# A change to a kernel

A Trainium2 kernel in raw Bass. Each change is traced through the code before it is run; then its result is given, and at the end why.

## The inputs

The reference program's inputs, by name, type and shape:

~~~text
x: float32 [8, 1024, 128]
adj: int32 [8, 1024, 1024]
L0_gnn_W: float32 [256, 128]
L0_gnn_b: float32 [128]
L1_gnn_Wqkv: float32 [384, 128]
L1_gnn_bqkv: float32 [384]
L1_gnn_Wo: float32 [128, 128]
L1_gnn_bo: float32 [128]
L1_gnn_ln1_g: float32 [128]
L1_gnn_ln1_b: float32 [128]
L1_gnn_W1: float32 [512, 128]
L1_gnn_b1: float32 [512]
L1_gnn_W2: float32 [128, 512]
L1_gnn_b2: float32 [128]
L1_gnn_ln2_g: float32 [128]
L1_gnn_ln2_b: float32 [128]
~~~

## The kernel

This version passes the check below. Parts that the changes do not touch are left out, as marked.

~~~python
import concourse.bass as bass
from concourse import mybir
from contextlib import ExitStack
fp32 = mybir.dt.float32
bf16 = mybir.dt.bfloat16
fp16 = mybir.dt.float16
i32 = mybir.dt.int32
ALU = mybir.AluOpType
ACT = mybir.ActivationFunctionType
AX = mybir.AxisListType
B, N, C = 8, 1024, 128
P = 128
T = N // P
HALF = N // 2
TH = T // 2
S = 25
LW = 32
DEST, COUNT = 25, 26
HEADS, D = 8, 16
DFF = 4 * C
FC = DFF // P
EPS = 1e-5
SCALE = 1.0 / D ** 0.5
MASKED = -float(2 ** 100)
GROUP = 4
SPAN = P // GROUP
VW = D + 1
UNITS = 4
STEPS = UNITS * T
SAFE = 60.0 / SCALE
CHUNKS = 8
CW = N // CHUNKS
MAGIC = float(0x5F3759DF)
NA = 13
BASE = [16, 11, 10, 9, 8, 7, 6, 5]
CUTS = [[18, 20, S], [12, S], [11, S], [10, S], [9, S], [8, S], [7, S], [6, S]]
L0B, BO, B12, BV = range(4)
G2, B2R = range(2)
PROJECTIONS = [(0, 0, 0), (1, 0, 0), (1, 0, 1), (0, 1, 0), (1, 1, 0), (1, 1, 1), (0, 0, 1), (0, 1, 1)]
FAR_AT = {0: [(0, 0), (1, 1)], 1: [(2, 0)], 2: [(3, 1), (4, 0)], 4: [(5, 1)], 5: [(6, 2)], 6: [(7, 2)]}
NEAR_AT = {17: [(0, 2), (1, 0)], 20: [(2, 2)], 21: [(3, 2)], 23: [(4, 2)], 24: [(5, 2), (6, 0)], 25: [(7, 2)]}
HID_AT = {9: [(0, 0), (1, 1)], 10: [(2, 0), (3, 1)], 13: [(4, 1), (5, 2)], 14: [(6, 1), (7, 2)]}
FFN_AT = {11: (0, 0), 12: (0, 1), 15: (1, 0), 16: (1, 1)}
PROJ_AT = {26: [(0, 0), (1, 1)], 27: [(2, 0), (3, 1)], 28: [(4, 2), (5, 0)], 29: [(6, 1), (7, 2)]}
MASK_AT = {7: 0, 9: 1, 11: 2, 13: 3, 15: 4, 17: 5, 19: 6, 21: 7}
AGGS = 4
class Chain:
    def __init__(self, eng, sem):
        self.eng, self.sem, self.n = eng, sem, 0
    def step(self, ins):
        ins.then_inc(self.sem, 1)
        self.n += 1
    def settle(self):
        self.eng.wait_ge(self.sem, self.n)
    def link(self, ins):
        self.step(ins)
        self.settle()
def program(nc, x, adj, L0_W, L0_b, Wqkv, bqkv, Wo, bo, ln1_g, ln1_b, W1, b1, W2, b2, ln2_g, ln2_b, out):
    h_rows = nc.dram_tensor("h_rows", [B * (N + 1), C], fp32).ap()
    lists = [nc.dram_tensor("neighbour_lists%d" % k, [N, LW], i32).ap() for k in range(2)]
    pooled = [nc.dram_tensor("pooled_rows%d" % k, [N, C], fp32).ap() for k in range(2)]
    ctx = ExitStack()
    with ctx:
        def sb(name, shape, dt=fp32):
            return ctx.enter_context(nc.sbuf_tensor(name, shape, dt))
        def sem(name):
            return ctx.enter_context(nc.semaphore(name))
        identf = sb("identf", [P, P])
        identb = sb("identb", [P, P], bf16)
        negident = sb("negident", [P, P], bf16)
        before = sb("before", [P, P], bf16)
# ... lines 72 to 126 left out
        y2 = h2T[:, :].rearrange("p (t c) -> p t c", t=T)
        q_near = sb("q_near", [P, 2, HALF])
        q_far = sb("q_far", [P, 2, 2, HALF])
        k_g0 = sb("k_g0", [P, N])
        k_g1 = sb("k_g1", [P, 2, N])
        va = sb("va", [P, 2, GROUP, T, VW])
        v_rows = sb("v_rows", [P, HEADS, T, VW])
        m1 = sb("m1", [P, T, N], bf16)
        barred = sb("barred", [P, T, N], bf16)
        probs = sb("probs", [P, 2, GROUP, HALF])
        ctx_raw = sb("ctx_raw", [P, HALF])
        rden = sb("rden", [P, TH, GROUP])
        ctxn = sb("ctxn", [P, T, C])
# ... lines 140 to 152 left out
        sc = ctx.enter_context(nc.psum_tensor("sc", [P, 4, HALF], fp32))
        cb = ctx.enter_context(nc.psum_tensor("cb", [P, HALF], fp32))
        m = ctx.enter_context(nc.psum_tensor("m", [P, 3, HALF], fp32))
# ... lines 156 to 211 left out
        s_far_counts = sem("far_counts")
        s_far_ready = sem("far_ready")
        s_near_counts = sem("near_counts")
        s_near_ready = sem("near_ready")
        s_scores = sem("scores")
# ... lines 217 to 235 left out
        ADJ = [s_adj_in0, s_adj_in1]
        VA = [s_va_in0, s_va_in1]
        VA_LOADS = 16 * (2 * GROUP - 1)
        W_LOADS = 16 * (1 + 3 + 1 + FC + 1 + 2 + 5 + 2 * 2 * GROUP + FC + 2)
        def live(g):
            return 0 <= g < B
        def rows_of(t):
            return t.rearrange("(t p) c -> p t c", p=P)
        def graph(t, g):
            return rows_of(t[g, :, :])
        def table(g):
            return h_rows[g * (N + 1):g * (N + 1) + N, :]
        def keys_of(g, f, kt):
            cols = slice(kt * P, (kt + 1) * P)
            return k_g1[:, f % 2, cols] if g else k_g0[:, cols]
        def queries_of(g, f, qh):
            return q_far[:, f % 2, g, :] if qh else q_near[:, g, :]
        def projected(j, f):
            a, g, h = PROJECTIONS[j]
            if a == 0:
                return queries_of(g, f, h)
            cols = slice(h * HALF, (h + 1) * HALF)
            return k_g1[:, f % 2, cols] if g else k_g0[:, cols]
        def slots_of(t, i, lo, hi):
            spans = []
            if lo < NA:
                spans.append(nba[:, i % 2, lo:min(hi, NA), :])
            if hi > NA:
                spans.append(nbb[:, max(lo, NA) - NA:hi - NA, :])
            return spans
        with nc.Block() as block:
            @block.sync
            def _(sp):
# ... lines 269 to 292 left out
                def load_list_tile(l, t):
                    i = l * T + t
                    if i >= 2:
                        sp.wait_ge(s_adj_used, i - 1)
                    sp.dma_start(adj_t[:, t % 2, :], adj[l, t * P:(t + 1) * P, :]).then_inc(ADJ[t % 2], 16)
# ... lines 298 to 308 left out
                def turn_values(f, hg):
                    sp.wait_ge(s_v_sb, 2 * f + 2)
                    if f:
                        sp.wait_ge(s_pv, STEPS * f - (0 if hg else T))
                    for a in range(GROUP):
                        at = a * SPAN
# ... lines 315 to 318 left out
                def sent(f):
                    for k in range(AGGS):
                        sp.wait_ge(s_pooled_out[k], 16 * T // AGGS * f)
                def store_half(p, h):
                    sp.wait_ge(s_out_ready, 2 * p + h + 1)
                    k = slice(h * TH, (h + 1) * TH)
                    sp.dma_start(graph(out, p)[:, k, :], y2[:, k, :]).then_inc(s_out_stored, 16)
                def load_x1_half(f, h):
                    k = slice(h * TH, (h + 1) * TH)
                    sp.dma_start(x1[:, f % 2, k, :], graph(x, f)[:, k, :]).then_inc(s_x1_in, 16)
# ... lines 329 to 403 left out
                def load_lists(r):
                    pool.wait_ge(s_lists_out, 16 * T * (r + 1))
                    k = r % 2
                    pool.dma_start(lsorted[:, k, :, :], rows_of(lists[k])).then_inc(s_lists_in, 16)
                def scatter_lists(r):
                    pool.wait_ge(s_ranks, 2 * (r + 1))
                    k = r % 2
                    for t in range(T):
                        pool.indirect_dma_start(out=lists[k][:, :], out_offset=bass.IndirectOffsetOnAxis(ap=rank_i[:, t:t + 1], axis=0),
                                                in_=lst[:, t, :], in_offset=None).then_inc(s_lists_out, 16)
                def send(f, t):
                    pool.wait_ge(s_pooled, f * T + t + 1)
                    k = f % 2
                    pool.indirect_dma_start(out=pooled[k][:, :], out_offset=bass.IndirectOffsetOnAxis(ap=lsorted[:, k, t, DEST:DEST + 1], axis=0),
                                            in_=agg[:, t % AGGS, :], in_offset=None).then_inc(s_pooled_out[t % AGGS], 16)
# ... lines 419 to 430 left out
                    def further(lo, cuts):
                        with pool.If(n > lo):
                            gather(lo, cuts[0], s_more[f][t])
                            if len(cuts) > 1:
                                further(cuts[0], cuts[1:])
# ... lines 436 to 466 left out
            def _(dve):
                ch = Chain(dve, s_chain)
                def moments(src, st, mv, tiles=(0, T)):
                    for t in range(*tiles):
                        ch.step(nc.vector.bn_stats(st[:, t, :], src(t)))
                    ch.settle()
                    for t in range(*tiles):
                        ch.step(nc.vector.bn_aggr(mv[:, t, :], st[:, t, :]))
                    ch.settle()
                def inverse_roots(mv, w, tiles=(0, T)):
                    k = slice(*tiles)
                    mv, w = mv[:, k, :], w[:, :, k]
# ... lines 479 to 492 left out
                def setup():
                    nc.vector.memset(lst[:, :, :], 0)
                    nc.vector.memset(cb[:, :], 0.0).then_inc(s_setup_dve, 1)
                    dve.wait_ge(s_setup, 2)
                    nc.vector.tensor_copy(prio[:, :], adj_m[:, :])
                    nc.vector.tensor_copy(level[:, :], level_i[:, :]).then_inc(s_setup_dve, 1)
                    dve.wait_ge(s_setup_dve, 2)
                def bias_tiles():
                    dve.wait_ge(s_w_in, W_LOADS)
                    dve.wait_ge(s_setup, 3)
                    ch.link(nc.vector.tensor_tensor(stage_rows[:, B12, :], stage_rows[:, B12, :], stage_b2, ALU.add))
                    ch.link(nc.vector.tensor_copy(stage_part[:, 0, :, :], stage_rows))
                    ch.link(nc.vector.tensor_copy(bias_t[0:1, :, :], stage_part[0:1, 0, :, :]))
                    ch.link(nc.vector.tensor_tensor(stage_rows, stage_rows, stage_part[:, 0, :, :], ALU.subtract))
                    ch.link(nc.vector.tensor_copy(stage_part[:, 1, :, :], stage_rows))
                    ch.link(nc.vector.tensor_copy(bias_t[32:33, :, :], stage_part[32:33, 1, :, :]))
                    ch.link(nc.vector.tensor_tensor(bias_t[64:65, :, :], stage_rows[64:65, :, :], stage_part[64:65, 1, :, :], ALU.subtract))
                    ch.link(nc.vector.tensor_scalar(diag1[:, :], identf[:, :], g1c[:, 0:1], None, ALU.mult))
                    dve.wait_ge(s_b1_ready, 1)
                    nc.vector.tensor_tensor(b1c[:, :], b1c[:, :], m[:, 0, 0:FC], ALU.add).then_inc(s_bias_ready, 1)
                def list_tile(l, t):
                    dve.wait_ge(ADJ[t % 2], 16 * (TH * l + t // 2 + 1))
                    nc.vector.scalar_tensor_tensor(out=keys[:, t, :], in0=adj_t[:, t % 2, :], scalar=0.0, in1=prio[:, :],
                                                   op0=ALU.not_equal, op1=ALU.mult).then_inc(s_adj_used, 1)
                    dve.wait_ge(s_adj_used, l * T + t + 1)
                    for c in range(CHUNKS):
                        ch.step(nc.vector.max(cand[:, t, 8 * c:8 * c + 8], keys[:, t, c * CW:(c + 1) * CW]))
                def merge_pair(t0):
                    pair = (t0, t0 + 1)
                    done = dict.fromkeys(pair, ch.n)
                    for k in range(4):
                        for t in pair:
                            dve.wait_ge(s_chain, done[t])
                            src = left[:, t % 2, :] if k else cand[:, t, :]
                            ch.step(nc.vector.max(vals[:, t, 8 * k:8 * k + 8], src))
                            done[t] = ch.n
                        if k < 3:
                            for t in pair:
                                dve.wait_ge(s_chain, done[t])
                                src = left[:, t % 2, :] if k else cand[:, t, :]
                                ch.step(nc.vector.match_replace(out=left[:, t % 2, :], in_to_replace=vals[:, t, 8 * k:8 * k + 8], in_values=src, imm_value=0.0))
                                done[t] = ch.n
                    ch.settle()
                def find_crowded():
                    eighth = cand[:, :, :].rearrange("p t (c k) -> p t c k", k=8)[:, :, :, 7]
                    ch.link(nc.vector.tensor_reduce(full[:, 1:1 + T], eighth, AX.X, ALU.max))
                    nc.vector.tensor_reduce(full[:, 0:1], full[:, 1:1 + T], AX.X, ALU.max).then_inc(s_full_ready, 1)
# ... lines 540 to 556 left out
                def make_lists(r):
                    ch.link(nc.vector.tensor_scalar(rprod[:, :, 0:S], vals[:, :, 0:S], 0.0, None, ALU.is_gt))
                    ch.link(nc.vector.tensor_reduce(cnt[:, :], rprod[:, :, 0:S], AX.X, ALU.add))
                    levels = level[:, :].rearrange("p (a v) -> p a v", a=1).to_broadcast([P, T, COUNT])
                    counts = cnt[:, :].rearrange("p (t a) -> p t a", a=1).to_broadcast([P, T, COUNT])
                    ch.step(nc.vector.tensor_tensor(above[:, :, :], counts, levels, ALU.is_gt))
                    ch.link(nc.vector.tensor_tensor(onehot[:, :, :], counts, levels, ALU.is_equal))
                    ch.link(nc.vector.tensor_reduce(rprod[:, 0, :], above[:, :, :].rearrange("p t v -> p v t"), AX.X, ALU.add))
                    nc.vector.tensor_copy(abovesum[:, :], rprod[:, 0, :]).then_inc(s_rank_in, 1)
                    if r:
                        dve.wait_ge(s_lists_out, 16 * T * r)
                    ch.step(nc.vector.tensor_scalar(lst[:, :, 0:S], vals[:, :, 0:S], -1.0, float(N + r * (N + 1)), ALU.mult, ALU.add))
                    ch.step(nc.vector.tensor_copy(lst[:, :, DEST:DEST + 1], node_i[:, :].rearrange("p (t a) -> p t a", a=1)))
                    nc.vector.tensor_copy(lst[:, :, COUNT:COUNT + 1], cnt[:, :].rearrange("p (t a) -> p t a", a=1)).then_inc(s_ranks, 1)
                def list_ranks(r):
                    dve.wait_ge(s_rank_counts, r + 1)
                    dve.wait_ge(s_ranks, 2 * r + 1)
                    ch.settle()
                    ch.link(nc.vector.tensor_tensor(rprod[:, :, :], m[:, 2, 0:T * COUNT].rearrange("p (t v) -> p t v", t=T), onehot[:, :, :], ALU.mult))
                    ch.link(nc.vector.tensor_reduce(cnt[:, :], rprod[:, :, :], AX.X, ALU.add))
                    nc.vector.tensor_copy(rank_i[:, :], cnt[:, :]).then_inc(s_ranks, 1)
                def pool_tile(f, t):
                    i = f * T + t
                    a = agg[:, t % AGGS, :]
                    if t == 0:
                        dve.wait_ge(s_lists_in, 16 * (f + 1))
                    n = dve.value_load(lsorted[0:1, f % 2, t, COUNT:COUNT + 1], min_val=0, max_val=S)
                    if i >= AGGS:
                        dve.wait_ge(s_pooled_out[t % AGGS], 16 * (i // AGGS))
                    dve.wait_ge(s_pool[t], 16 * BASE[t] * (f + 1))
                    def fold(v):
                        ch.link(nc.vector.tensor_reduce(aggx[:, :], v.rearrange("p k c -> p c k"), AX.X, ALU.max))
                        ch.link(nc.vector.tensor_tensor(a, a, aggx[:, :], ALU.max))
                    def further(level):
                        lo, hi = BASE[t], CUTS[t][level]
                        at = ch.n
                        if level + 1 < len(CUTS[t]):
                            with dve.If(n > hi):
                                further(level + 1)
                            many, ch.n = ch.n - at, at
                            with dve.Else():
                                dve.wait_ge(s_more[f][t], 16 * (hi - lo))
                                for v in slots_of(t, i, lo, hi):
                                    fold(v)
                                if many > ch.n - at:
                                    dve.sem_inc(s_chain, many - (ch.n - at))
                            ch.n = at + many
                        else:
                            dve.wait_ge(s_more[f][t], 16 * (hi - lo))
                            for v in slots_of(t, i, lo, hi):
                                fold(v)
                    first, *rest = slots_of(t, i, 0, BASE[t])
                    ch.link(nc.vector.tensor_reduce(a, first.rearrange("p k c -> p c k"), AX.X, ALU.max))
                    for v in rest:
                        fold(v)
                    at = ch.n
                    with dve.If(n > BASE[t]):
                        further(0)
                    with dve.Else():
                        dve.sem_inc(s_chain, ch.n - at)
                    ch.settle()
                    dve.sem_inc(s_pooled, 1)
                def context(g, u):
                    qh, hg = divmod(u, 2)
                    dve.wait_ge(s_ctx_rows, UNITS * g + u + 1)
                    c = m[:, 2, :].rearrange("p (t g d) -> p t g d", t=TH, g=GROUP)
                    ch.link(nc.vector.reciprocal(rden[:, :, :], c[:, :, :, D]))
                    rd = rden[:, :, :].rearrange("p t (g a) -> p t g a", a=1).to_broadcast([P, TH, GROUP, D])
                    o = ctxn[:, qh * TH:(qh + 1) * TH, hg * GROUP * D:(hg + 1) * GROUP * D].rearrange("p t (g d) -> p t g d", d=D)
                    nc.vector.tensor_tensor(o, c[:, :, :, 0:D], rd, ALU.mult).then_inc(s_ctxn, 1)
                def residual(p):
                    for h in range(2):
                        dve.wait_ge(s_proj_ready, 2 * p + h + 1)
                        k = slice(h * TH, (h + 1) * TH)
                        nc.vector.scalar_tensor_tensor(out=y[:, k, :], in0=h2[:, p % 2, k, :], scalar=0.0,
                                                       in1=m[:, h, :].rearrange("p (t c) -> p t c", t=TH), op0=ALU.max, op1=ALU.add).then_inc(s_y_ready, 1)
                    dve.wait_ge(s_y_ready, 2 * p + 2)
                    moments(lambda t: y[:, t, :], st3, mv3)
                    ch.link(inverse_roots(mv3, nw3))
                    for t in range(T):
                        nc.vector.tensor_scalar(y[:, t, :], y[:, t, :], nw3[:, 4, t:t + 1], nw3[:, 3, t:t + 1], ALU.mult, ALU.add).then_inc(s_n_ready, 1)
                def finish(p, h):
                    tiles = (h * TH, (h + 1) * TH)
                    k = slice(*tiles)
                    def ffn(t):
                        return m[:, h, t % TH * C:(t % TH + 1) * C]
                    dve.wait_ge(s_ffn_ready, 2 * p + h + 1)
                    moments(ffn, st4, mv4, tiles)
                    ch.link(inverse_roots(mv4, nw4, tiles))
                    dve.wait_ge(s_qk_ready, 8 * min(p + 2, B))
                    if p:
                        dve.wait_ge(s_out_stored, 32 * p)
                    for t in range(*tiles):
                        nc.vector.tensor_scalar(y2[:, t, :], ffn(t), nw4[:, 4, t:t + 1], nw4[:, 3, t:t + 1], ALU.mult, ALU.add).then_inc(s_ffn_used, 1)
                    dve.wait_ge(s_ffn_used, T * p + (h + 1) * TH)
                    ch.link(nc.vector.tensor_tensor(y2[:, k, :], y2[:, k, :], rows[:, G2:G2 + 1, :].to_broadcast([P, TH, C]), ALU.mult))
                    dve.wait_ge(s_x1b, p + 1)
                    nc.vector.tensor_tensor(y2[:, k, :], y2[:, k, :], x1[:, p % 2, k, :], ALU.add).then_inc(s_out_ready, 1)
                def linear(f):
                    dve.wait_ge(s_x1_in, 32 * (f + 1))
                    for h in range(2):
                        dve.wait_ge(s_lin_ready, 2 * f + h + 1)
                        v = x1[:, f % 2, h * TH:(h + 1) * TH, :]
                        nc.vector.scalar_tensor_tensor(out=v, in0=m[:, h, :].rearrange("p (t c) -> p t c", t=TH), scalar=0.0, in1=v,
                                                       op0=ALU.max, op1=ALU.add).then_inc(s_lin_used, 1)
                    dve.wait_ge(s_lin_used, 2 * f + 2)
                    moments(lambda t: x1[:, f % 2, t, :], st2, mv2)
                    ch.link(inverse_roots(mv2, nw2))
                    for h in range(2):
                        for t in range(h * TH, (h + 1) * TH):
                            last = nc.vector.tensor_scalar(h2[:, f % 2, t, :], x1[:, f % 2, t, :], nw2[:, 4, t:t + 1], nw2[:, 3, t:t + 1], ALU.mult, ALU.add)
                        last.then_inc(s_h2_ready, 1)
                def largest(f):
                    def amax_of(j, a, g, v):
                        ch.step(nc.vector.tensor_reduce(amax[:, a, g, j:j + 1], v, AX.X, ALU.max, apply_absolute_value=True))
                    dve.wait_ge(s_qk_sb, 8 * f + 3)
                    amax_of(0, 0, 0, q_near[:, 0, :])
                    amax_of(0, 1, 0, k_g0[:, 0:HALF])
                    amax_of(1, 1, 0, k_g0[:, HALF:N])
                    dve.wait_ge(s_qk_sb, 8 * f + 6)
                    amax_of(0, 0, 1, q_near[:, 1, :])
                    amax_of(0, 1, 1, k_g1[:, f % 2, 0:HALF])
                    amax_of(1, 1, 1, k_g1[:, f % 2, HALF:N])
                def largest_rest(f):
                    def amax_of(j, a, g, v):
                        ch.step(nc.vector.tensor_reduce(amax[:, a, g, j:j + 1], v, AX.X, ALU.max, apply_absolute_value=True))
                    dve.wait_ge(s_qk_sb, 8 * f + 8)
                    amax_of(1, 0, 0, q_far[:, f % 2, 0, :])
                    amax_of(1, 0, 1, q_far[:, f % 2, 1, :])
                    ch.settle()
                    ch.link(nc.vector.tensor_reduce(pmax[:, :, :], amax[:, :, :, :], AX.X, ALU.max))
                    nc.vector.tensor_tensor(prod[:, :], pmax[:, 0, :], pmax[:, 1, :], ALU.mult).then_inc(s_prod_ready, 1)
                    dve.wait_ge(s_flag_row, f + 1)
                    ch.link(nc.vector.tensor_reduce(nflag[0:1, :], m[0:1, 2, 0:HEADS], AX.X, ALU.max))
                    nc.vector.tensor_scalar(nflag_i[0:1, f % 2:f % 2 + 1], nflag[0:1, :], SAFE, None, ALU.is_gt).then_inc(s_nflag, 1)
                def wide_maxima(g, qh):
                    dve.wait_ge(s_nflag, g + 1)
                    wide = dve.value_load(nflag_i[0:1, g % 2:g % 2 + 1], min_val=0, max_val=1)
                    count = HEADS * TH
                    at = (2 * g + qh) * count
                    with dve.If(wide > 0):
                        for i in range(count):
                            dve.wait_ge(s_gscores, at + i + 1)
                            nc.vector.tensor_reduce(shift[:, i:i + 1], sc[:, 2 * (i % 2):2 * (i % 2) + 2, :].rearrange("p a n -> p (a n)"),
                                                    AX.X, ALU.max).then_inc(s_gmax, 1)
                        dve.wait_ge(s_gmax, at + count)
                        nc.vector.tensor_scalar(shift[:, :], shift[:, :], -1.0, None, ALU.mult).then_inc(s_gshift, 1)
                        dve.wait_ge(s_gshift_row, 2 * g + qh + 1)
                        nc.vector.tensor_copy(shf[:, :], sc[0:count, 0, 0:P]).then_inc(s_gshift, 1)
                    with dve.Else():
                        dve.sem_inc(s_gmax, count)
                        dve.sem_inc(s_gshift, 2)
                setup()
                for s in range(-3, B + 1):
                    g, p, f, r, l = s, s - 1, s + 1, s + 2, s + 3
                    if live(g):
                        wide_maxima(g, 0)
                    if live(f):
                        pool_tile(f, 3)
                    if live(p):
                        context(p, 3)
                    if live(r):
                        find_crowded()
                        crowded_tiles(r)
                        make_lists(r)
                    if live(f):
                        pool_tile(f, 4)
                    if live(p):
                        residual(p)
                    if live(f):
                        pool_tile(f, 5)
                    if live(r):
                        list_ranks(r)
                    if s == -2:
                        bias_tiles()
                    if live(l):
                        list_tile(l, 0)
                    if live(f):
                        pool_tile(f, 6)
                    if live(g):
                        context(g, 0)
                    if live(l):
                        dve.wait_ge(s_x_in, 16 * (l + 1))
                        moments(lambda t: xh[:, t, :], st1, mv1)
                        inverse_roots(mv1, nw1).then_inc(s_rstd1, 1)
                        list_tile(l, 1)
                        merge_pair(0)
                    late = live(f) and not live(g)
                    if live(l) and not late:
                        list_tile(l, 2)
                        list_tile(l, 3)
                        merge_pair(2)
                    if live(f):
                        pool_tile(f, 7)
                    if live(p):
                        finish(p, 0)
                    if live(g):
                        wide_maxima(g, 1)
                    if live(p):
                        finish(p, 1)
                    if live(g):
                        context(g, 1)
                    if live(f):
                        linear(f)
                    if live(r):
                        pool_tile(r, 0)
                    if live(l) and not late:
                        list_tile(l, 4)
                    if live(r):
                        pool_tile(r, 1)
                    if live(g):
                        context(g, 2)
                    if live(l) and not late:
                        list_tile(l, 5)
                        merge_pair(4)
                    if live(f):
                        largest(f)
                    if live(l) and not late:
                        list_tile(l, 6)
                    if live(r):
                        pool_tile(r, 2)
                    if live(f):
                        largest_rest(f)
                    if live(l) and late:
                        for t in range(2, T - 2, 2):
                            list_tile(l, t)
                            list_tile(l, t + 1)
                            merge_pair(t)
                        list_tile(l, 6)
                    if live(l):
                        list_tile(l, 7)
                        merge_pair(6)
            @block.scalar
            def _(act):
                def setup():
                    act.wait_ge(s_setup, 3)
                    for a in range(2):
                        act.wait_ge(s_wT_ready, 1)
                        nc.scalar.activation(wqk[:, a, :, :].rearrange("p g (h w) -> p (g h) w", h=GROUP)[:, :, 0:D],
                                             sc[:, 0, a * C:(a + 1) * C].rearrange("p (h d) -> p h d", d=D), ACT.Copy)
                    nc.scalar.activation(wv[:, :], sc[:, 0, 2 * C:3 * C], ACT.Copy)
                    nc.scalar.activation(woT[:, :], sc[:, 0, 3 * C:4 * C], ACT.Copy).then_inc(s_wT_sb, 1)
                    act.wait_ge(s_wT_ready, 2)
                    nc.scalar.activation(stage_w1, sc[:, 1, :], ACT.Copy)
                    nc.scalar.activation(w1T[:, :], sc[:, 1, :], ACT.Copy, scale=g1c[:, 0:1]).then_inc(s_wT_sb, 1)
                    act.wait_ge(s_wT_ready, 3)
                    nc.scalar.activation(w2T[:, :, :], sc[:, 2, :].rearrange("p (c o) -> p c o", c=FC), ACT.Copy).then_inc(s_wT_sb, 1)
                def half_out(dst, bank, ready, n, done, func=ACT.Copy):
                    act.wait_ge(ready, n)
                    nc.scalar.activation(dst, m[:, bank, :], func).then_inc(done, 1)
                def halves_out(dst, g, ready, done, func=ACT.Copy):
                    for h in range(2):
                        half_out(dst[:, h * HALF:(h + 1) * HALF], h, ready, 2 * g + h + 1, done, func)
                def bar(g, kt, bank, half, counts, done):
                    act.wait_ge(counts, T * g + kt + 1)
                    nc.scalar.activation(barred[:, kt, half * HALF:(half + 1) * HALF], m[:, bank, :], ACT.Relu, bias=1.0, scale=-1.0).then_inc(done, 1)
                def exps(g, n):
                    i = STEPS * g + n
                    for pair in range(2):
                        act.wait_ge(s_scores, 2 * i + pair + 1)
                        if i >= 2 and pair == 0:
                            act.wait_ge(s_pv, i - 1)
                        nc.scalar.activation(probs[:, i % 2, 2 * pair:2 * pair + 2, :], sc[:, 2 * pair:2 * pair + 2, :], ACT.Exp, scale=SCALE).then_inc(s_probs, 1)
                def context_out(g, u):
                    act.wait_ge(s_pv, STEPS * g + T * (u + 1))
                    if UNITS * g + u:
                        act.wait_ge(s_ctx_rows, UNITS * g + u)
                    nc.scalar.activation(ctx_raw[:, :], cb[:, :], ACT.Copy).then_inc(s_ctx_sb, 1)
                def load_mask_tile(i):
                    f, t = divmod(i, T)
                    act.dma_start(adj_m[:, :], adj[f, t * P:(t + 1) * P, :]).then_inc(s_mask_in, 16)
                def mask_tile(f, t):
                    i = T * f + t
                    act.wait_ge(s_mask_in, 16 * (i + 1))
                    nc.scalar.activation(m1[:, t, :], adj_m[:, :], ACT.Relu).then_inc(s_m1_ready, 1)
                    if i + 1 < B * T:
                        act.wait_ge(s_m1_ready, i + 1)
                        load_mask_tile(i + 1)
                def first_norm(l, t):
                    if t == 0:
                        act.wait_ge(s_rstd1, l + 1)
                    nc.scalar.activation(xh[:, t, :], xh[:, t, :], ACT.Relu, bias=nw1[:, 3, t:t + 1], scale=nw1[:, 4, t:t + 1]).then_inc(s_h_ready, 1)
                def hidden(p, c, bank):
                    half, k = divmod(c, FC)
                    act.wait_ge(s_hid_ready, 2 * FC * p + c + 1)
                    if half and k == 0:
                        act.wait_ge(s_ffn_ready, 2 * p + 1)
                    nc.scalar.activation(hid[:, k, :], m[:, bank, :], ACT.Relu, bias=b1c[:, k:k + 1]).then_inc(s_hid_sb, 1)
                def projection(f, j, bank):
                    a, hg, _h = PROJECTIONS[j]
                    act.wait_ge(s_qk_ready, 8 * f + j + 1)
                    nc.scalar.activation(projected(j, f), m[:, bank, :], ACT.Identity, bias=bqk[:, a, hg:hg + 1]).then_inc(s_qk_sb, 1)
                def value_rows(f, h):
                    act.wait_ge(s_v_ready, 2 * f + h + 1)
                    if f and h == 0:
                        act.wait_ge(s_va_in0, VA_LOADS * f)
                        act.wait_ge(s_va_in1, VA_LOADS * f)
                    nc.scalar.activation(v_rows[:, :, h * TH:(h + 1) * TH, 0:D].rearrange("p g t d -> p t g d"),
                                         m[:, h, :].rearrange("p (t g d) -> p t g d", t=TH, d=D), ACT.Copy).then_inc(s_v_sb, 1)
                setup()
                act.wait_ge(s_setup_dve, 2)
                load_mask_tile(0)
                for s in range(-3, B + 1):
                    g, p, f, r, l = s, s - 1, s + 1, s + 2, s + 3
                    for n in range(STEPS):
                        if live(g):
                            exps(g, n)
                        if n == 0 and live(p):
                            context_out(p, 3)
                        if n in (8, 16, 24) and live(g):
                            context_out(g, n // T - 1)
                        if live(g):
                            for kt, bank in FAR_AT.get(n, ()):
                                bar(g, kt, bank, 1, s_far_counts, s_far_ready)
                        if n == 3 and live(p):
                            halves_out(turned, p, s_ctxT_ready, s_ctxT_sb)
                        if n == 8 and live(p):
                            halves_out(turned, p, s_nT_ready, s_nT_sb)
                        if live(p):
                            for c, bank in HID_AT.get(n, ()):
                                hidden(p, c, bank)
                        if live(f) and n in MASK_AT:
                            mask_tile(f, MASK_AT[n])
                        if live(l) and n in (22, 23):
                            for t in range((n - 22) * TH, (n - 21) * TH):
                                first_norm(l, t)
                        if live(f):
                            if n in (18, 19):
                                h = n - 18
                                half_out(hT[:, h * HALF:(h + 1) * HALF], 0, s_hT_ready, 2 * f + h + 1, s_hT_sb)
                            for kt, bank in NEAR_AT.get(n, ()):
                                bar(f, kt, bank, 0, s_near_counts, s_near_ready)
                            if n == 20:
                                halves_out(aT, f, s_aT_ready, s_aT_sb)
                            if n == 25:
                                if p >= 0:
                                    act.wait_ge(s_out_stored, 32 * (p + 1))
                                halves_out(h2T, f, s_h2T_ready, s_h2T_sb, ACT.Relu)
                            if n == 30:
                                value_rows(f, 0)
                                value_rows(f, 1)
                            for j, bank in PROJ_AT.get(n, ()):
                                projection(f, j, bank)
            @block.tensor
            def _(pe):
                freed = [None, None, None]
                def refill(bank):
                    if freed[bank]:
                        pe.wait_ge(*freed[bank])
                def bias_rows(bank, j):
                    nc.tensor.matmul(m[:, bank, :], onesb[:, :], bias_t[:, j:j + 1, :].to_broadcast([P, TH, C]), start=True, stop=False)
                def transposes(bank, src, done):
                    refill(bank)
                    for t in range(TH):
                        last = nc.tensor.transpose(m[:, bank, t * C:(t + 1) * C], src[:, t, :], identf[:, :])
                    last.then_inc(done, 1)
                def setup():
                    pe.wait_ge(s_w_in, W_LOADS)
                    pe.wait_ge(s_setup, 3)
                    for g in range(3):
                        for j in range(4):
                            k = 4 * g + j
                            last = nc.tensor.transpose(sc[:, g, j * C:(j + 1) * C], wstage[:, k * C:(k + 1) * C], identf[:, :])
                        last.then_inc(s_wT_ready, 1)
                    pe.wait_ge(s_wT_sb, 3)
                    for c in range(FC):
                        last = nc.tensor.matmul(m[:, 0, c:c + 1], stage_w1[:, c * P:(c + 1) * P], g1c[:, 1:2], start=True, stop=True)
                    last.then_inc(s_b1_ready, 1)
                    freed[0] = (s_bias_ready, 1)
                def count_edges(f, kt, bank, half, counts):
                    pe.wait_ge(s_m1_ready, T * f + (T if half else max(kt + 1, TH)))
                    refill(bank)
                    o = m[:, bank, :]
                    nc.tensor.matmul(o, identb[:, :], m1[:, kt, half * HALF:(half + 1) * HALF], start=True, stop=False)
                    if kt // TH == half:
                        a = kt % TH * P
                        nc.tensor.matmul(o[:, a:a + P], identb[:, :], identb[:, :], start=False, stop=False)
                    for j in range(TH):
                        last = nc.tensor.matmul(o[:, j * P:(j + 1) * P], m1[:, half * TH + j, kt * P:(kt + 1) * P], identb[:, :],
                                                start=False, stop=(j == TH - 1))
                    last.then_inc(counts, 1)
                def rank_counts(r):
                    pe.wait_ge(s_rank_in, r + 1)
                    refill(2)
                    for t in range(T):
                        o = m[:, 2, t * COUNT:(t + 1) * COUNT]
                        nc.tensor.matmul(o, onesb[:, :], abovesum[:, :], start=True, stop=False)
                        for e in range(t):
                            nc.tensor.matmul(o, onesb[:, :], onehot[:, e, :], start=False, stop=False)
                        last = nc.tensor.matmul(o, before[:, :], onehot[:, t, :], start=False, stop=True)
                    last.then_inc(s_rank_counts, 1)
                    freed[2] = (s_ranks, 2 * (r + 1))
                def wide_scores(g, qh, hint):
                    i0 = STEPS * g + 2 * T * qh
                    if i0:
                        pe.wait_ge(s_probs, 2 * i0)
# ... lines 953 to 962 left out
                def wide_pass(g, qh):
                    count = HEADS * TH
                    at = (2 * g + qh) * count
                    pe.wait_ge(s_far_ready if qh else s_near_ready, T * (g + 1))
                    for i in range(count):
                        h, tq = divmod(i, TH)
# ... lines 969 to 972 left out
                        for kt in range(T):
                            o = sc[:, 2 * (i % 2) + kt // TH, kt % TH * P:(kt % TH + 1) * P]
                            nc.tensor.matmul(o, q[a:a + SPAN, tq * P:(tq + 1) * P], keys_of(h // GROUP, g, kt)[a:a + SPAN, :], start=True, stop=False)
                            cols = slice(qh * HALF + tq * P, qh * HALF + (tq + 1) * P)
                            for c in range(GROUP):
                                b = (c + h) % GROUP
                                last = nc.tensor.matmul(o[:, c * SPAN:(c + 1) * SPAN], barred[:, kt, cols], negident[:, b * SPAN:(b + 1) * SPAN],
                                                        start=False, stop=(c == GROUP - 1))
                        last.then_inc(s_gscores, 1)
                    pe.wait_ge(s_gshift, 4 * g + 2 * qh + 1)
                    nc.tensor.transpose(sc[0:count, 0, 0:P], shift[:, :], identf[:, :]).then_inc(s_gshift_row, 1)
                    pe.wait_ge(s_shift_in, 16 * HEADS * (2 * g + qh + 1))
                    pe.br("ready_%d_%d" % (g, qh))
                def scores(g, n):
                    i = STEPS * g + n
                    u, kt = divmod(n, T)
                    qh, hg = divmod(u, 2)
# ... lines 990 to 993 left out
                    if u == 0:
                        pe.wait_ge(s_near_ready, T * g + kt + 1)
                    if u == 2:
                        pe.wait_ge(s_far_ready, T * g + kt + 1)
                    k, q = keys_of(hg, g, kt), queries_of(hg, g, qh)
                    for a in range(GROUP):
                        part = slice(a * SPAN, (a + 1) * SPAN)
                        nc.tensor.matmul(sc[:, a, :], k[part, :], q[part, :], start=True, stop=False)
                    for a in range(GROUP):
                        for c in range(GROUP):
                            b = slice((c + a) % GROUP * SPAN, ((c + a) % GROUP + 1) * SPAN)
                            last = nc.tensor.matmul(sc[c * SPAN:(c + 1) * SPAN, a, :], negident[b, b], barred[b, kt, qh * HALF:(qh + 1) * HALF],
                                                    start=False, stop=True)
                        if a % 2:
                            last.then_inc(s_scores, 1)
                def contexts(i):
                    g, n = divmod(i, STEPS)
                    u, kt = divmod(n, T)
                    pe.wait_ge(s_probs, 2 * i + 2)
                    if i == 0:
                        pe.wait_ge(s_setup_dve, 1)
                    if n in (0, T):
                        pe.wait_ge(VA[u], VA_LOADS * (g + 1))
                    if kt == 0 and UNITS * g + u:
                        pe.wait_ge(s_ctx_sb, UNITS * g + u)
                    for a in range(GROUP):
                        last = nc.tensor.matmul(cb[a * SPAN:a * SPAN + VW, :], va[:, u % 2, a, kt, :], probs[:, i % 2, a, :],
                                                start=(kt == 0), stop=(kt == T - 1))
                    last.then_inc(s_pv, 1)
                def context_rows(g, u):
                    pe.wait_ge(s_ctx_sb, UNITS * g + u + 1)
                    refill(2)
                    for t in range(TH):
                        last = nc.tensor.transpose(m[:, 2, t * P:(t + 1) * P], ctx_raw[:, t * P:(t + 1) * P], identf[:, :])
                    last.then_inc(s_ctx_rows, 1)
                    freed[2] = (s_ctxn, UNITS * g + u + 1)
                def project(p, h):
                    refill(h)
                    bias_rows(h, BO)
                    pe.wait_ge(s_ctxT_sb, 2 * p + h + 1)
                    for t in range(TH):
                        cols = slice((h * TH + t) * P, (h * TH + t + 1) * P)
                        last = nc.tensor.matmul(m[:, h, t * C:(t + 1) * C], turned[:, cols], woT[:, :], start=False, stop=(t == TH - 1))
                    last.then_inc(s_proj_ready, 1)
                    freed[h] = (s_y_ready, 2 * p + h + 1)
                def hidden(p, c, bank):
                    half, k = divmod(c, FC)
                    pe.wait_ge(s_nT_sb, 2 * p + half + 1)
                    refill(bank)
                    nc.tensor.matmul(m[:, bank, :], w1T[:, k * P:(k + 1) * P], turned[:, half * HALF:(half + 1) * HALF], start=True, stop=True).then_inc(s_hid_ready, 1)
                    freed[bank] = (s_hid_sb, 2 * FC * p + c + 1)
                def forward(p, half, part):
                    if part == 0:
                        refill(half)
                        bias_rows(half, B12)
                    pe.wait_ge(s_hid_sb, 2 * FC * p + (half + 1) * FC)
                    for t in range(2 * part, 2 * part + 2):
                        o = m[:, half, t * C:(t + 1) * C]
# ... lines 1052 to 1058 left out
                def linear(f, h):
                    refill(h)
                    bias_rows(h, L0B)
                    pe.wait_ge(s_hT_sb, 2 * f + h + 1)
                    pe.wait_ge(s_aT_sb, 2 * f + h + 1)
                    for t in range(TH):
                        cols = slice((h * TH + t) * P, (h * TH + t + 1) * P)
                        o = m[:, h, t * C:(t + 1) * C]
                        nc.tensor.matmul(o, hT[:, cols], w_l0[:, 0, :], start=False, stop=False)
                        last = nc.tensor.matmul(o, aT[:, cols], w_l0[:, 1, :], start=False, stop=(t == TH - 1))
                    last.then_inc(s_lin_ready, 1)
                    freed[h] = (s_lin_used, 2 * f + h + 1)
# ... lines 1071 to 1080 left out
                def projection(f, j, bank):
# ... lines 1082 to 1084 left out
                    if a == 0:
                        nc.tensor.matmul(m[:, bank, :], wqk[:, a, hg, :], half, start=True, stop=True).then_inc(s_qk_ready, 1)
                    else:
                        tiles = half.rearrange("p (t n) -> p t n", t=TH)
# ... lines 1089 to 1098 left out
                for s in range(-3, B + 1):
                    g, p, f, r, l = s, s - 1, s + 1, s + 2, s + 3
                    for n in range(STEPS):
# ... lines 1102 to 1135 left out
                        if live(r):
                            if n == 3:
                                pe.wait_ge(s_full_ready, r + 1)
                                refill(2)
                                nc.tensor.transpose(m[0:1, 2, 0:P], full[:, 0:1], identf[:, :]).then_inc(s_full_rows, 1)
                                freed[2] = (s_rank_in, r + 1)
                            if n == 7:
# ... lines 1143 to 1175 left out
_INS = ['x', 'adj', 'L0_gnn_W', 'L0_gnn_b', 'L1_gnn_Wqkv', 'L1_gnn_bqkv', 'L1_gnn_Wo', 'L1_gnn_bo', 'L1_gnn_ln1_g', 'L1_gnn_ln1_b',
        'L1_gnn_W1', 'L1_gnn_b1', 'L1_gnn_W2', 'L1_gnn_b2', 'L1_gnn_ln2_g', 'L1_gnn_ln2_b']
_OUTS = [((B, N, C), 'float32')]
def kernel(**inputs):
# ... lines 1180 to 1185 left out
    for name in _INS:
        a = _np.ascontiguousarray(inputs[name])
        arrays[f"in_{name}_dram"] = a
        args.append(nc.dram_tensor(f"in_{name}_dram", a.shape, _mybir.dt.from_np(a.dtype), kind="ExternalInput").ap())
    for i, (shape, dtype) in enumerate(_OUTS):
        dt = _mybir.dt.from_np(_np.dtype(dtype))
        args.append(nc.dram_tensor(f"out_{i}_dram", shape, dt, kind="ExternalOutput").ap())
# ... lines 1193 to 1196 left out
~~~

## The check

Each version is built for the chip and then run in the instruction-level simulator with its race detector on. The run must end, and the outputs must be finite and agree with the reference within bounds. A version can fail by a data race, a semaphore race, a deadlock, NaN or inf, wrong values, a read of memory that it has not written, or a refusal by the build. The simulator fills memory that was never written with NaN and refuses most reads of bytes that still belong to an earlier tile.

## Change 1, to the kernel above

~~~diff
--- before.py
+++ after.py
@@ -37,11 +37,13 @@
 L0B, BO, B12, BV = range(4)
 G2, B2R = range(2)
 PROJECTIONS = [(0, 0, 0), (1, 0, 0), (1, 0, 1), (0, 1, 0), (1, 1, 0), (1, 1, 1), (0, 0, 1), (0, 1, 1)]
-FAR_AT = {0: [(0, 0), (1, 1)], 1: [(2, 0)], 2: [(3, 1), (4, 0)], 4: [(5, 1)], 5: [(6, 2)], 6: [(7, 2)]}
-NEAR_AT = {17: [(0, 2), (1, 0)], 20: [(2, 2)], 21: [(3, 2)], 23: [(4, 2)], 24: [(5, 2), (6, 0)], 25: [(7, 2)]}
+FAR_AT = {0: [(0, 0), (1, 1)], 2: [(2, 0), (3, 1)], 4: [(4, 2)], 6: [(5, 2)], 9: [(6, 2)], 11: [(7, 2)]}
+NEAR_AT = {17: [(0, 2)], 19: [(1, 2)], 20: [(2, 2)], 21: [(3, 2)], 23: [(4, 2)], 24: [(5, 2)], 27: [(6, 2)], 30: [(7, 2)]}
 HID_AT = {9: [(0, 0), (1, 1)], 10: [(2, 0), (3, 1)], 13: [(4, 1), (5, 2)], 14: [(6, 1), (7, 2)]}
 FFN_AT = {11: (0, 0), 12: (0, 1), 15: (1, 0), 16: (1, 1)}
 PROJ_AT = {26: [(0, 0), (1, 1)], 27: [(2, 0), (3, 1)], 28: [(4, 2), (5, 0)], 29: [(6, 1), (7, 2)]}
+FAR_BANK = {kt: bank for pairs in FAR_AT.values() for kt, bank in pairs}
+NEAR_BANK = {kt: bank for pairs in NEAR_AT.values() for kt, bank in pairs}
 MASK_AT = {7: 0, 9: 1, 11: 2, 13: 3, 15: 4, 17: 5, 19: 6, 21: 7}
 AGGS = 4
 class Chain:
@@ -624,6 +626,22 @@
                     rd = rden[:, :, :].rearrange("p t (g a) -> p t g a", a=1).to_broadcast([P, TH, GROUP, D])
                     o = ctxn[:, qh * TH:(qh + 1) * TH, hg * GROUP * D:(hg + 1) * GROUP * D].rearrange("p t (g d) -> p t g d", d=D)
                     nc.vector.tensor_tensor(o, c[:, :, :, 0:D], rd, ALU.mult).then_inc(s_ctxn, 1)
+                def bar_far(g, *tiles):
+                    if g:
+                        dve.wait_ge(s_scores, 2 * STEPS * g)
+                    for kt in tiles:
+                        dve.wait_ge(s_far_counts, T * g + kt + 1)
+                        bar(kt, 1, FAR_BANK[kt]).then_inc(s_far_ready, 1)
+                def bar_near(f, *tiles):
+                    if f:
+                        dve.wait_ge(s_scores, 2 * (STEPS * (f - 1) + 2 * T))
+                    for kt in tiles:
+                        dve.wait_ge(s_near_counts, T * f + kt + 1)
+                        bar(kt, 0, NEAR_BANK[kt]).then_inc(s_near_ready, 1)
+                def bar(kt, half, bank):
+                    cols = slice(half * HALF, (half + 1) * HALF)
+                    return nc.vector.scalar_tensor_tensor(out=barred[:, kt, cols], in0=m[:, bank, :], scalar=-1.0, in1=m1[:, kt, cols],
+                                                          op0=ALU.mult, op1=ALU.is_ge)
                 def residual(p):
                     for h in range(2):
                         dve.wait_ge(s_proj_ready, 2 * p + h + 1)
@@ -711,8 +729,11 @@
                     g, p, f, r, l = s, s - 1, s + 1, s + 2, s + 3
                     if live(g):
                         wide_maxima(g, 0)
+                        bar_far(g, 0, 1)
                     if live(f):
                         pool_tile(f, 3)
+                    if live(g):
+                        bar_far(g, 2, 3)
                     if live(p):
                         context(p, 3)
                     if live(r):
@@ -721,8 +742,12 @@
                         make_lists(r)
                     if live(f):
                         pool_tile(f, 4)
+                    if live(g):
+                        bar_far(g, 4)
                     if live(p):
                         residual(p)
+                    if live(g):
+                        bar_far(g, 5)
                     if live(f):
                         pool_tile(f, 5)
                     if live(r):
@@ -731,10 +756,13 @@
                         bias_tiles()
                     if live(l):
                         list_tile(l, 0)
+                    if live(g):
+                        bar_far(g, 6)
                     if live(f):
                         pool_tile(f, 6)
                     if live(g):
                         context(g, 0)
+                        bar_far(g, 7)
                     if live(l):
                         dve.wait_ge(s_x_in, 16 * (l + 1))
                         moments(lambda t: xh[:, t, :], st1, mv1)
@@ -754,18 +782,26 @@
                         wide_maxima(g, 1)
                     if live(p):
                         finish(p, 1)
+                    if live(f):
+                        bar_near(f, 0)
                     if live(g):
                         context(g, 1)
                     if live(f):
+                        bar_near(f, 1, 2, 3)
                         linear(f)
+                        bar_near(f, 4)
                     if live(r):
                         pool_tile(r, 0)
                     if live(l) and not late:
                         list_tile(l, 4)
+                    if live(f):
+                        bar_near(f, 5)
                     if live(r):
                         pool_tile(r, 1)
                     if live(g):
                         context(g, 2)
+                    if live(f):
+                        bar_near(f, 6)
                     if live(l) and not late:
                         list_tile(l, 5)
                         merge_pair(4)
@@ -776,6 +812,7 @@
                     if live(r):
                         pool_tile(r, 2)
                     if live(f):
+                        bar_near(f, 7)
                         largest_rest(f)
                     if live(l) and late:
                         for t in range(2, T - 2, 2):
@@ -807,9 +844,6 @@
                 def halves_out(dst, g, ready, done, func=ACT.Copy):
                     for h in range(2):
                         half_out(dst[:, h * HALF:(h + 1) * HALF], h, ready, 2 * g + h + 1, done, func)
-                def bar(g, kt, bank, half, counts, done):
-                    act.wait_ge(counts, T * g + kt + 1)
-                    nc.scalar.activation(barred[:, kt, half * HALF:(half + 1) * HALF], m[:, bank, :], ACT.Relu, bias=1.0, scale=-1.0).then_inc(done, 1)
                 def exps(g, n):
                     i = STEPS * g + n
                     for pair in range(2):
@@ -828,6 +862,8 @@
                 def mask_tile(f, t):
                     i = T * f + t
                     act.wait_ge(s_mask_in, 16 * (i + 1))
+                    if f and t == 0:
+                        act.wait_ge(s_far_ready, T * f)
                     nc.scalar.activation(m1[:, t, :], adj_m[:, :], ACT.Relu).then_inc(s_m1_ready, 1)
                     if i + 1 < B * T:
                         act.wait_ge(s_m1_ready, i + 1)
@@ -865,9 +901,6 @@
                             context_out(p, 3)
                         if n in (8, 16, 24) and live(g):
                             context_out(g, n // T - 1)
-                        if live(g):
-                            for kt, bank in FAR_AT.get(n, ()):
-                                bar(g, kt, bank, 1, s_far_counts, s_far_ready)
                         if n == 3 and live(p):
                             halves_out(turned, p, s_ctxT_ready, s_ctxT_sb)
                         if n == 8 and live(p):
@@ -884,8 +917,6 @@
                             if n in (18, 19):
                                 h = n - 18
                                 half_out(hT[:, h * HALF:(h + 1) * HALF], 0, s_hT_ready, 2 * f + h + 1, s_hT_sb)
-                            for kt, bank in NEAR_AT.get(n, ()):
-                                bar(f, kt, bank, 0, s_near_counts, s_near_ready)
                             if n == 20:
                                 halves_out(aT, f, s_aT_ready, s_aT_sb)
                             if n == 25:
@@ -927,13 +958,12 @@
                     pe.wait_ge(s_m1_ready, T * f + (T if half else max(kt + 1, TH)))
                     refill(bank)
                     o = m[:, bank, :]
-                    nc.tensor.matmul(o, identb[:, :], m1[:, kt, half * HALF:(half + 1) * HALF], start=True, stop=False)
-                    if kt // TH == half:
-                        a = kt % TH * P
-                        nc.tensor.matmul(o[:, a:a + P], identb[:, :], identb[:, :], start=False, stop=False)
                     for j in range(TH):
+                        loops = half * TH + j == kt
                         last = nc.tensor.matmul(o[:, j * P:(j + 1) * P], m1[:, half * TH + j, kt * P:(kt + 1) * P], identb[:, :],
-                                                start=False, stop=(j == TH - 1))
+                                                start=True, stop=not loops)
+                        if loops:
+                            last = nc.tensor.matmul(o[:, j * P:(j + 1) * P], identb[:, :], identb[:, :], start=False, stop=True)
                     last.then_inc(counts, 1)
                 def rank_counts(r):
                     pe.wait_ge(s_rank_in, r + 1)
~~~

### Trace

1. Hunks in order.
- Constants: `FAR_AT` and `NEAR_AT` are re-timed, mostly to PSUM bank 2 of `m`. `FAR_BANK` and `NEAR_BANK` are new host dictionaries.
- Vector engine: `bar_far`, `bar_near` and `bar` are new. They write `barred`, read `m` and `m1`, wait on `s_scores` and the counts, and increment `s_far_ready` and `s_near_ready`.
- Vector loop: calls are placed at many points. `bar_far(g, 6)` precedes `pool_tile(f, 6)`, and `bar_far(g, 7)` follows `context(g, 0)`.
- Scalar engine: `bar` and its calls are removed. `mask_tile` gains `act.wait_ge(s_far_ready, T * f)` when `f and t == 0`.
- Tensor engine: `count_edges` drops the direct `m1` product. Each column block now has its own `start=True`, plus an identity for the diagonal block.

2. Is the arithmetic unchanged? Before, the count was m1 plus its transpose plus identity, and `Relu(1 - count)` gave 1 only for a count of 0. Now the bank holds transpose plus identity, and `in0 * -1.0 >= in1` compares -count with m1. `m1` comes out of a Relu, so it is non-negative, and a count is non-negative too. The comparison holds only when both are 0, giving 1.0. For 0/1 adjacency the values agree.

3. Does a second `start=True` in one bank destroy a block? The Trainium skill's PSUM page says `first_mm` clears bits over the bank and quadrants, not data. For kt = 2, half = 0: j = 0 and j = 1 write their 128 columns, j = 2 starts and at once adds the identity, then j = 3 starts. The identity meets bits set by its own block's start, and no earlier block is accumulated into again. `last` is the j = 3 product, or the identity when kt % 4 is 3. The counts are sound.

4. Is the new operation legal? `scalar_tensor_tensor` on the vector engine takes `m[:, bank, :]` in PSUM as fp32 and `m1[:, kt, cols]` in SBUF as bf16, with a bf16 SBUF output. That is one PSUM tensor input, and all three have [128, 512]. No refusal is seen.

5. Who writes `m1` before the vector engine reads it? `count_edges` keeps its wait on `s_m1_ready`: for half 0 and kt = 6 it is T*f + 7, so tile 6 exists although PE no longer reads it for that product. `bar_near` waits on `s_near_counts`, incremented by PE after that wait. The chain scalar, tensor, vector closes the read.

6. `barred` write after read. `bar_far(g)` waits for `s_scores` at 64*g, meaning every score of graphs below g. `bar_near(f)` waits for 2*(32*(f-1)+16), meaning both units with qh = 0 of graph f-1. For f = 1 this is 32, that is steps 0 to 15 of graph 0. The ranges match. Whether the wide path's reads are equally covered depends on left-out lines of `wide_pass` and `scores`.

7. `m1` write after read. The vector engine now reads `m1[:, kt, HALF:]` late, so `mask_tile(f, 0)` waits for `s_far_ready >= T * f`. With f = 1 that is 8, all eight far tiles of graph 0. Near reads are covered as well: the scalar engine has passed `exps(g, 7)`, whose `s_scores` follows PE's wait on `s_near_ready` at T*g + 8. No overwrite can slip through. The question left is whether that wait can be met where it stands.

8. First trip with both live: s = 0, so g = 0, f = 1, p = -1. The scalar loop reaches n = 7, runs `exps(0, 7)`, then `MASK_AT` gives 7: 0 and `mask_tile(1, 0)` runs. It waits on `s_mask_in`, then on `s_far_ready` at 8. Nothing after this point on the scalar queue is issued until then, including n = 8.

9. Who supplies the eighth increment? Only the printed `bar_far` increments `s_far_ready`. In stage s = 0 the vector engine issues `bar_far(0, 0, 1)`, `(2, 3)`, `(4)`, `(5)`, `(6)`, which is seven, then `pool_tile(1, 6)`, then `context(0, 0)`, and only then `bar_far(0, 7)`.

10. What does `context(0, 0)` need? Its line is `dve.wait_ge(s_ctx_rows, UNITS * g + u + 1)`, which is 1. PE increments `s_ctx_rows` in `context_rows(0, 0)`, whose first line is `pe.wait_ge(s_ctx_sb, UNITS * g + u + 1)`, also 1. `s_ctx_sb` is incremented by the scalar engine's `context_out`. For graph 0, unit 0, it is called under `if n in (8, 16, 24) and live(g)` with `n // T - 1` = 0, that is at n = 8. The call at n = 0 needs p live, and p = -1 here. So `s_ctx_sb` is still 0 while the scalar engine stands at n = 7.

11. The circle: scalar at n = 7 waits for `bar_far(0, 7)`; on the vector engine that comes only behind `context(0, 0)`; PE needs `s_ctx_sb` at 1; that comes from scalar at n = 8. Could an initial surplus break it? All increments are singles, and no earlier stage has a live g or p, since s = -1 gives g = -1. Could PE raise `s_ctx_rows` otherwise? The only printed increment is in `context_rows`. No schedule opens the circle.

12. A further sign: `FAR_AT` places tile 7's count at 11, while `mask_tile(f, 0)` comes at 7. The PE lines that use the table are left out, so nothing more is claimed there; step 11 does not need them.

13. Could something fail earlier? In s = -1, `bar_near(0, ...)` has no `s_scores` wait and f = 0 skips the new scalar wait, so that stage has no such circle in the printed lines. The bank releases after near and far counts lie in left-out lines, as do `projection`, `forward`, `turn_values` and `value_rows`; no race there can be shown. `s_far_ready` and `s_near_ready` each have one incrementing engine in the printed code, with monotone waits, so no semaphore race follows.

14. Weighing: arithmetic, PSUM flags, legality and the `m1` ordering hold. The added wait in `mask_tile` stands one step before the `context_out` that its own supply needs. The stop is certain on every schedule, at the first stage with g = 0 and f = 1. The forecast is a deadlock.

Verdict before the run: it deadlocks (chance of passing: 2 in 100).

### Result

The version deadlocked.

~~~text
DeadlockException: Deadlock detected!
simulate(): machine quiescent with 42 timeline(s) still parked — deadlock:
  core 0 I-17456: parked on SemWait { wait: SyncWait { sync_type: semaphore, id: 230, ant_name: Some("far_ready"), wait_mode: sem_ge_imm, wait_value: Some(8), wait_reg: None }, receive_overhead_ns: 8 }
  core 0 I-210: parked on SemWait { wait: SyncWait { sync_type: semaphore, id: 111, ant_name: Some("adj_used"), wait_mode: sem_ge_imm, wait_value: Some(26), wait_reg: None }, receive_overhead_ns: 0 }
  core 0 I-21455: parked on SemWait { wait: SyncWait { sync_type: semaphore, id: 234, ant_name: Some("probs"), wait_mode: sem_ge_imm, wait_value: Some(18), wait_reg: None }, receive_overhead_ns: 29 }
~~~

## Trying a fix

Step 11 found this: `far_ready` at 8 is the wait in `mask_tile(1, 0)`; `probs` at 18 is a wait of PE, lacking `exps(0, 8)`; `adj_used` at 26 needs `list_tile(3, 1)`, behind `context(0, 0)`. Tiles 0 to 3 need only their own far bar; tiles 4 to 7 need all eight.

~~~diff
--- before.py
+++ after.py
@@ -863,6 +863,6 @@
                     i = T * f + t
                     act.wait_ge(s_mask_in, 16 * (i + 1))
-                    if f and t == 0:
-                        act.wait_ge(s_far_ready, T * f)
+                    if f:
+                        act.wait_ge(s_far_ready, T * (f - 1) + (t + 1 if t < TH else T))
                     nc.scalar.activation(m1[:, t, :], adj_m[:, :], ACT.Relu).then_inc(s_m1_ready, 1)
                     if i + 1 < B * T:
~~~

At n = 7 the scalar engine now needs only `bar_far(0, 0, 1)`, which stands before `context(0, 0)`. The full count is first needed at n = 15, after `context_out(0, 0)` at n = 8. Far counts read only m1 tiles 4 to 7, so tiles 0 to 3 stay safe. The risks are the left-out tensor order around n = 11, the bank releases and a second hidden fault in the near bars. A pass is more likely than not. Chance of passing: 77 in 100.

The patched version passed the check.

The pass confirms that the per-tile waits open the circle and that no race shows in the simulator; the patched version was not run on a chip. The patch cures the fault and keeps the whole change. Its wait is slightly wider than the reads demand: tile 4 needs all eight far counts but only five far bars, yet waits for eight bars. Whether `probs` at 18 is `contexts(8)` is left open, since left-out lines of `scores` may wait for the same value.

## Why change 1 failed

The deciding rule, from the code: an in-order queue must not wait for an increment that depends on its own later instruction. Before the change the scalar queue ran its far `bar` calls itself by n = 6, ahead of `mask_tile` at n = 7, with no such wait. The circle is one of semaphores, so a chip would hang too (not run).

The trace in hindsight. Steps 8 to 11 decided it, and they hold.

Step 3 is false in "or the identity when kt % 4 is 3": `loops = half * TH + j == kt` also needs the tile's half, so kt = 7 with half 0 and kt = 3 with half 1 end in the product. Nothing rests on it.

The patched version's pass settles, in the simulator only, the doubts left open about bank releases, the tensor order around n = 11 and the wide path's reads, as far as the check exercises them. Steps 6, 12 and 13 marked the left-out lines as such and rested no verdict on them.

To carry over. When work moves to another engine and a wait is added for its last increment, follow that engine's queue up to the increment and check that nothing ahead of it needs a later instruction of the waiting queue. Where something does, narrow the wait towards the reads that the overwritten tile really has; a wider wait is also correct if it closes no circle.
